# A change to a kernel

A Trainium2 kernel in Tile. Each change is traced through the code before it is run; then its result is given, and at the end why.

## The inputs

From the reference program:

~~~python
kernel_name = 'mk_conv_attn_hybrid_d4_conv_nchw96_3f3673'
~~~

The reference program's inputs, by name, type and shape:

~~~text
x: float32 [4, 96, 64, 64]
L0_conv_Win: float32 [192, 96]
L0_conv_conv_w: float32 [192, 1, 3, 3]
L0_conv_conv_b: float32 [192]
L0_conv_sel_w: float32 [4, 38, 192]
L0_conv_dt_w: float32 [4, 192, 6]
L0_conv_dt_b: float32 [4, 192]
L0_conv_A_logs: float32 [768, 16]
L0_conv_Ds: float32 [768]
L0_conv_ln_g: float32 [192]
L0_conv_ln_b: float32 [192]
L0_conv_Wout: float32 [96, 192]
L1_conv_w1: float32 [576, 96]
L1_conv_g1: float32 [576]
L1_conv_b1: float32 [576]
L1_conv_m1: float32 [576]
L1_conv_v1: float32 [576]
L1_conv_wd: float32 [576, 1, 3, 3]
L1_conv_gd: float32 [576]
L1_conv_bd: float32 [576]
L1_conv_md: float32 [576]
L1_conv_vd: float32 [576]
L1_conv_w2: float32 [96, 576]
L1_conv_g2: float32 [96]
L1_conv_b2: float32 [96]
L1_conv_m2: float32 [96]
L1_conv_v2: float32 [96]
L2_attn_w1: float32 [192, 96]
L2_attn_bn1_gamma: float32 [192]
L2_attn_bn1_beta: float32 [192]
L2_attn_bn1_mean: float32 [192]
L2_attn_bn1_var: float32 [192]
L2_attn_r: float32 [192, 192]
L2_attn_i: float32 [192, 192]
L2_attn_rb: float32 [192]
L2_attn_ib: float32 [192]
L2_attn_w2: float32 [96, 192]
L2_attn_bn2_gamma: float32 [96]
L2_attn_bn2_beta: float32 [96]
L2_attn_bn2_mean: float32 [96]
L2_attn_bn2_var: float32 [96]
L2_ffn_W1: float32 [384, 96]
L2_ffn_b1: float32 [384]
L2_ffn_W2: float32 [96, 384]
L2_ffn_b2: float32 [96]
L3_attn_Wqkv: float32 [96, 288]
L3_attn_bqkv: float32 [288]
L3_attn_Wff: float32 [96, 96]
L3_attn_bff: float32 [96]
L3_ffn_W1: float32 [384, 96]
L3_ffn_b1: float32 [384]
L3_ffn_W2: float32 [96, 384]
L3_ffn_b2: float32 [96]
~~~

## The kernel

This version passes the check below. Parts that the changes do not touch are left out, as marked.

~~~python
from contextlib import ExitStack, nullcontext
from itertools import chain
import numpy as np
import concourse.bass as bass
import concourse.tile as tile
from concourse import mybir
from concourse._compat import with_exitstack
F32 = mybir.dt.float32
F16 = mybir.dt.float16
F8 = mybir.dt.float8e5
AF = mybir.ActivationFunctionType
ALU = mybir.AluOpType
AX = mybir.AxisListType
PSUM = bass.MemoryType.PSUM
B, C, H, W = 4, 96, 64, 64
L = H * W
K, NS, R, DI = 4, 16, 6, 192
NE = R + 2 * NS
HID, NT1 = 576, 5
FF = 4 * C
CH = 512
NCH = L // CH
RPC = CH // W
NTOK = L // 128
NI, NJ = DI // 32, NS // 4
ROWB = 256
# ... lines 27 to 32 stand in the diff
WORK = {"weights": 47.0, "turn": 70.0, "front": 417.0, "conv": 447.0,
        "spectral": 111.2, "layer_2": 231.0, "product": 1.2, "layer_3": 153.6, "layer_3_turn": 223.6}
RATE = 6.0
SHARE = {"pe": (3.0, 3.2), "act": (2.4, 2.8), "dve": (1.5, 2.0)}
NQ, NG, NPAIR = 4, HID // 32, H // 2
COLS = [
    ("convb_a", 1), ("convb_b", 1), ("ds_a", 4), ("ds_b", 4), ("one", 1),
    ("lng_a", 1), ("lng_b", 1), ("lnb_a", 1), ("lnb_b", 1),
    ("gd", 5), ("bd", 5), ("md", 5), ("vd", 5),
# ... lines 42 to 51 left out
CST = [
    ("ident", 128), ("two", 128), ("cen_a", ROWB), ("cen_b", ROWB), ("stack", 32), ("diag", 32), ("grp", C), ("mean_a", C), ("mean_b", C),
    ("cen", 128), ("mean", 128), ("r1", 128), ("r2", 128), ("mask", C),
]
def _offsets(fields):
    at, out = 0, {}
# ... lines 58 to 66 left out
def hybrid_kernel(ctx: ExitStack, tc: tile.TileContext, a: dict):
    pe, ac, dv = ((lambda us, banks=0, ind=False, e=e: (e, us, banks, ind)) for e in ("pe", "act", "dve"))
    wait = lambda n: ("wait", n, 0, False)
    nc = tc.nc
    mm = nc.tensor.matmul
    act = nc.scalar.activation
    load = nc.sync.dma_start
    store = nc.sync.dma_start
    pool = lambda name, bufs=1, **kw: ctx.enter_context(tc.tile_pool(name=name, bufs=bufs, **kw))
# ... lines 76 to 78 left out
    dram2 = pool("dram2", bufs=2, space=bass.MemoryType.DRAM)
    BANKS = {"mm": 3, "da": 4, "y": 1}
    alone = []
    def turns(of):
        of.append(of.pop(0))
        return of[-1]
    def bank(tag="mm", turn=True):
        if alone and tag == "mm" and turn:
            tag = turns(alone)
        if tag == "mm":
            held_banks[0] += 1
        return psum.tile([128, CH], F32, name=f"ps_{tag}", tag=tag, bufs=BANKS[tag])
# ... lines 91 to 101 left out
        at = COL[name].start + i
        return cols[rows, at : at + 1]
    def load_row(out, name):
        load(out, a["rows"][:, ROW[name]].partition_broadcast(out.shape[0]))
        return out
    def rsqrt(out, var):
        act(out, var, AF.Ln, bias=eps[: out.shape[0]])
        act(out, out, AF.Exp, scale=-0.5)
    def batch_norm(s, t, g, b, m, v):
        yield ac(0.4)
        rsqrt(s, v)
        yield dv(0.3)
# ... lines 114 to 139 stand in the diff
        for i in range(sets):
            t = dram1.tile(shape, F32, name=f"{name}{i}")
            if zero is not None:
                zero(t)
            out.append(t)
        return out
    d_delta = [images(f"delta{k}_", [NCH, DI, CH], sets=3) for k in range(K)]
    d_du = [images(f"du{k}_", [NCH, DI, CH], sets=3) for k in range(K)]
    d_bc = [images(f"bc{k}_", [NCH, 2 * NS, CH], sets=3) for k in range(K)]
    d_y = [images(f"y{k}_", [NCH, 256, CH]) for k in range(K)]
    d_yt = images("yt_", [NCH, DI, CH])
    d_skip = images("skip_", [NCH, DI, CH], sets=B)
    d_x1 = images("x1_", [128, H + 2, W + 2], lambda t: store(t, a["padded"]))
    d_x2, d_half, d_x4 = (images(n, [C, L]) for n in ("x2_", "half_", "x4_"))
    def chunk(c):
        return slice(c * CH, (c + 1) * CH)
    def split(t):
        return t.rearrange("p (a b) -> p a b", a=RPC)
    def view(t, o, c):
        if o == 0:
            return split(t[:, chunk(c)])
# ... lines 161 to 175 left out
    wa2 = small.tile([128, 2, C], F32, name="wa2")
# ... lines 177 to 180 left out
    rib = small.tile([128, DI], F32, name="rib")
# ... lines 182 to 185 left out
    ffn = [(small.tile([128, FF], F8, name=f"w1q{n}"), small.tile([128, 3, C], F8, name=f"w2q{n}"),
            small.tile([128, 4], F32, name=f"bq{n}")) for n in range(2)]
    def scratch(t):
        at = 0
        def take(parts, *shape):
            nonlocal at
            n = int(np.prod(shape))
            at += n
            out = t[:parts, at - n : at]
            return out if len(shape) == 1 else out.rearrange("p (a b) -> p a b", b=shape[1])
        return take
    def first_weights():
        take = scratch(big("weights"))
        win = take(128, DI)
        load(win, a["win_t"])
        load_row(taps.rearrange("p t d -> p (t d)"), "convw")
        load(sel, a["sel"])
        load(dtw, a["dtw"])
        load(cst[:, : CS["grp"].start], a["cst"][:, : CS["grp"].start])
        load(cst[:, CS["grp"].stop :], a["cst"][:, CS["grp"].stop :])
# ... lines 206 to 208 left out
        load(pre, a["pre"])
# ... lines 210 to 216 left out
    def later_weights():
        for t, n in ((w1, "w1_t"), (w2, "w2_t"), (wkv, "wkv"), (wq, "wq_t"), (wff, "wff"), (wa2, "wa2_t")):
            load(t, a[n])
        take = scratch(big("weights"))
        wo_a, wo_b = take(128, C), take(64, C)
        load(wo_a, a["wout_t"][0:128])
        load(wo_b, a["wout_t"][128:DI])
# ... lines 224 to 231 left out
        yield dv(0.8)
# ... lines 233 to 236 left out
        for wc, lo in ((wc_a, 0), (wc_b, 128)):
# ... lines 238 to 241 left out
            yield dv(0.3)
            nc.vector.tensor_copy(wc, p[:, :C])
            free()
        yield ac(1.6)
        rsqrt(s1, v1)
        yield ac(0.4)
        rsqrt(v2r, v2r)
        yield dv(0.9)
        nc.vector.tensor_mul(s1, s1, g1)
        yield dv(0.9)
        nc.vector.tensor_mul(t1, m1, s1)
        yield dv(0.9)
        nc.vector.tensor_sub(t1, b1, t1)
        yield dv(1.1)
        nc.vector.tensor_mul(w1[:C], w1[:C], s1[:C])
        nc.vector.tensor_copy(w1[C : C + 1], t1[C : C + 1])
        yield dv(1.1)
# ... lines 259 to 272 left out
        for at in (0, 1):
# ... lines 274 to 277 left out
        for part in range(3):
# ... lines 279 to 303 left out
        for at in (0, 1):
# ... lines 305 to 313 left out
        for n, (w1f, w2f), (wq1, wq2, bq) in zip(("f2", "f3"), floats, ffn):
# ... lines 315 to 323 left out
    def later(out, t, then=None):
        to_store.append((out, t, then))
# ... lines 326 to 331 left out
    def ahead(n, first, items):
        items, got = list(items), []
        for i, item in enumerate(items):
            while len(got) < min(i + 1 + n, len(items)):
                got.append(first(items[len(got)]))
            yield item, got[i]
    def in_turn(items, make, matmuls, take, evict, depth=2, ready=None):
        made = []
        def oldest():
            p, item, at = made.pop(0)
            yield take[:3] + (at,)
            evict(p, item)
            free()
        items, n = iter(items), 0
        while True:
            while ready is not None and not ready(n):
                yield wait(1)
            item = next(items, None)
            if item is None:
                break
            yield make[:3] + (n > 0,)
            p = bank()
            matmuls(p, item)
            made.append((p, item, clock[0]))
            n += 1
            if len(made) == depth:
                yield from oldest()
        while made:
            yield from oldest()
# ... lines 361 to 403 left out
    def input_conv(b, u, c, there, done):
# ... lines 405 to 425 left out
        for e in (0, 1):
            for dup in (0, 64):
                yield ac(0.6)
                act(ub[dup : dup + 64, chunk(c + e)], p[64 * e : 64 * e + 64], AF.Identity,
                    bias=col("convb_b", rows=slice(64 * e, 64 * e + 64)))
        free()
        yield ac(4.8)
        with tc.high_priority():
            cs = slice(c * CH, (c + 2) * CH)
            act(ua[:, cs], ua[:, cs], AF.Silu)
            last = act(ub[:, cs], ub[:, cs], AF.Silu)
# ... lines 437 to 442 left out
    def scan_inputs(b, u, o, c, done):
# ... lines 444 to 451 left out
        mm(p, lhsT=sel[:, o, 0, :], rhs=view(ua, o, c), start=True, stop=False)
        mm(p, lhsT=sel[:, o, 1, :], rhs=view(ub, o, c), start=False, stop=True)
        yield ac(0.7)
        xd = tmp("xd")
        act(xd, p, AF.Identity, bias=col("one"))
# ... lines 457 to 459 left out
        for part in range(3):
# ... lines 461 to 477 left out
            nc.vector.scalar_tensor_tensor(p, p, 0.0, z, ALU.max, ALU.add)
            yield dv(0.85)
            g = tmp("g")
            nc.vector.tensor_mul(split(g), split(p), view(ub if part == 2 else ua, o, c))
            for rows, k, ch in at:
                later(d_du[k][i][c][ch], g[rows])
            yield ac(0.6)
            nc.scalar.copy(z, p)
            free(behind=True)
            for rows, k, ch in at:
                later(d_delta[k][i][c][ch], z[rows])
        traced[b].add((o, c))
    def turn(b):
        im = b % 2
        early = b == B - 1
        while scanned[b] < (2 if early else 3) * NCH:
            yield wait(1)
        parts = [big("ya"), big("yb")]
        for lo in (128, 0) if early else (0, 128):
            for t, k in zip(parts, (1, 3)):
                load(t[:, :L].rearrange("p (c l) -> p c l", c=NCH),
                     d_y[k][im][:, lo : lo + 128, :].rearrange("c p l -> p c l"))
            rows = not (early and lo == 128)
            def fetch(c):
                y, u = (t[:, L + c % 4 * CH : L + c % 4 * CH + CH] for t in parts)
                if rows:
                    load(y, d_y[0][im][c, lo : lo + 128])
                load(u[: min(128, DI - lo)], d_skip[b][c, lo : min(lo + 128, DI)])
                return y, u
            whole = lo == 0
            m, add = (128, const("ident")) if whole else (64, const("two")[:, :64])
            skip = skips[:, 0] if whole else skips[:64, 1, :64]
            def added(p, of):
                c, (y, u) = of
                p = p[:m]
                for n, t in enumerate(parts):
                    rhs = t[:, :L].rearrange("p (w h) -> p h w", h=H)[:, c * RPC : (c + 1) * RPC, :]
                    mm(split(p), lhsT=add, rhs=rhs, start=n == 0, stop=False)
                if rows:
                    mm(p, lhsT=add, rhs=y, start=False, stop=False)
                mm(p, lhsT=skip, rhs=u[: skip.shape[0]], start=False, stop=True)
            def stored(p, of):
                s = tmp("yrow")[:m]
                nc.scalar.copy(s, p[:m])
                later(d_yt[im][of[0]][lo : lo + m], s)
            chunks = ahead(1, fetch, range(NCH))
            ready = (lambda n: scanned[b] >= 2 * NCH + min(n + 2, NCH)) if early and rows else (lambda n: True)
            yield wait(10)
            yield from in_turn(chunks, pe(3.8, 1), added, ac(0.6), stored, ready=ready)
            yield wait(2)
    def scan_outputs(b, done):
        there = lambda c: scanned[b] >= 4 * NCH - c
        def fetch(c):
            out = []
            yt, y0, y2 = (of[b % 2][c] for of in (d_yt, d_y[0], d_y[2]))
            for part in (yt[:128], y2[:128], yt[128:], y2[128:]) + ((y0[128:],) if b == B - 1 else ()):
                s = arrival("ypart")
                load(s[: part.shape[0]], part)
                out.append(s[: part.shape[0]])
            return out
        coming = None
        for c in reversed(range(NCH)):
            while not there(c):
                yield wait(1)
            if coming is None:
                coming = fetch(c)
                yield wait(3)
            parts, coming = coming, None
            y = []
            for name, of in (("ident", parts[:2]), ("two", parts[2:])):
                yield pe(1.8, 1, name == "two")
                p = bank()
                for n, s in enumerate(of):
                    mm(p, lhsT=const(name, slice(0, s.shape[0])), rhs=s, start=n == 0, stop=n == len(of) - 1)
                yield ac(0.6)
                y.append(tmp("yrow"))
                nc.scalar.copy(y[-1], p)
                free()
            x = tmp("xc")
            load(x[:C], a["x"][b][:, chunk(c)])
            if c > 0 and there(c - 1):
                coming = fetch(c - 1)
            yield from output_norm(b, c, x, y)
            yield wait(1)
            done.add(c)
    def output_norm(b, c, x, y):
        im = b % 2
        q = []
        for lo in (0, 128):
# ... lines 567 to 570 left out
            yield ac(0.7)
            s = tmp("sq")
            act(s, p, AF.Square)
            free()
            q.append(s)
# ... lines 576 to 579 left out
        yield ac(1.3)
# ... lines 581 to 587 left out
        yield dv(0.7)
        nc.vector.tensor_mul(po[:C], r[:C], po[:C])
        yield dv(0.75)
        nc.vector.scalar_tensor_tensor(x[:C], po[:C], wout_bias, x[:C], ALU.add, ALU.add)
        free()
        later(d_x1[im][:C, 1 + c * RPC : 1 + (c + 1) * RPC, 1 : W + 1], split(x[:C]))
    def conv_block(b):
        im = b % 2
        held = {"read": 0}
# ... lines 597 to 602 stand in the diff
            held["ring"] = ring
            at = [(held["h"], 8 * 8 * (W + 2) + n * CH) for n in range(3)]
            at += [(held["w"], 6 * NG * 32 + 18 * (W + 2) + n * CH) for n in range(2)]
            held["spare"] = [t[:, lo : lo + CH] for t, lo in at]
            yield dv(0.3)
            for edge in (0, W + 1):
                nc.vector.memset(ring[:, :, :, edge : edge + 1], 0.0)
# ... lines 610 to 621 stand in the diff
                        yield wait(1)
                    yield pe(0.9, 1, True)
                    p = bank()
                    for n in range(4):
                        mm(p[32 * n : 32 * n + 32], lhsT=w1[:, 32 * g : 32 * g + 32], rhs=xin[:, n : n + 15 : 2, 1 : W + 1],
                           start=True, stop=True)
                    yield ac(0.6)
                    h = held["ring"][:, len(ready) % 8]
                    act(h[:, :, 1 : W + 1], split(p), AF.Relu)
                    free()
                    ready.append((h, clock[0]))
        def rows(c):
            h2 = []
            for q, groups in enumerate(quads):
# ... lines 636 to 642 stand in the diff
                    yield pe(2.7, 1, True)
                    p = bank()
                    for dx in range(3):
                        for n, (i, o) in enumerate(where):
                            mm(p[32 * n : 32 * n + 32], lhsT=held["wd"][:, groups[i], o, dx, :],
                               rhs=here[i][:, :, dx : dx + W], start=dx == 0, stop=dx == 2)
                    if out == outs[-1]:
                        held["read"] += len(groups)
                    yield ac(0.8)
                    h = held["spare"][len(h2) // 2] if len(h2) % 2 == 0 else tmp("h2")
                    act(h, p, AF.Relu, bias=td[:, q : q + 1], scale=sd[:, q : q + 1])
                    free()
                    h2.append(h)
            o = [tmp("o"), tmp("o")]
            for out in (0, 1):
# ... lines 658 to 661 left out
                        yield pe(1.8)
                    mm(po[:C], lhsT=w2[:, q, :], rhs=h2[2 * q + out], start=q == 0, stop=False)
                mm(po[:C], lhsT=w2[:, NQ + out, :], rhs=h2[2 * NQ], start=False, stop=True)
                for half in (0, 1):
                    yield dv(0.6)
                    nc.vector.scalar_tensor_tensor(
                        o[half].rearrange("p (r o w) -> p r o w", o=2, w=W)[:C, :, out, :],
                        split(po[:C])[:, 4 * half : 4 * half + 4, :], t2,
# ... lines 670 to 683 stand in the diff
            for _ in range(NCH):
                while not to_norm:
                    yield wait(1)
                x, c = to_norm.pop(0)
                yield from layer_norm(x[:C], xn_rows(c, C), C)
        return [Stage("conv", 4, norms(), scan_outputs(b, done), blocks(), expansions())]
    def layer_norm(x, out, rows=128):
        yield pe(0.9, 1)
        p = bank()
        mm(p, lhsT=const("cen", slice(0, x.shape[0])), rhs=x, start=True, stop=True)
        yield ac(0.7)
        r = tmp("r")
# ... lines 696 to 698 left out
        mm(v, lhsT=const("mean"), rhs=r, start=True, stop=True)
        yield ac(1.3)
        rsqrt(r, v)
        free()
        yield dv(0.85)
        if out.dtype == F8:
# ... lines 705 to 708 left out
    def feed_forward(x, weights):
        wq1, wq2, bq = weights
        xq = tmp("xq", (128, CH), F8)
        yield from layer_norm(x[:C], xq)
        hq = tmp("hq", (128, 3, CH), F8)
        for m in range(3):
            yield pe(0.5, 1, m > 0)
            p = bank()
            mm(p, lhsT=wq1[:, m * 128 : (m + 1) * 128], rhs=xq, start=True, stop=True)
            yield ac(0.65)
            acc = tmp("acc16", (128, CH), F16)
            nc.scalar.copy(acc, p)
            free()
            if alone or m == 1:
                yield dv(0.75)
                nc.vector.tensor_scalar(acc, acc, bq[:, m : m + 1], 0.0, ALU.add, ALU.max)
# ... lines 725 to 731 stand in the diff
                yield ac(0.65)
                nc.scalar.activation(hq[:, m, :], acc, AF.Copy, saturate=False)
        yield pe(1.4, 1)
        p = bank()
        for m in range(3):
            mm(p[:C], lhsT=wq2[:, m, :], rhs=hq[:, m, :], start=m == 0, stop=m == 2)
        yield ac(0.65)
# ... lines 739 to 750 stand in the diff
        mm(p[:C], lhsT=const("ident", slice(0, C))[:, :C], rhs=x[:C], start=False, stop=True)
        yield ac(0.65)
        nc.scalar.copy(x[:C], p[:C])
        free()
    def residual(p, x, bias):
        if alone:
            yield dv(0.75)
            nc.vector.scalar_tensor_tensor(x[:C], p[:C], bias, x[:C], ALU.add, ALU.add)
        else:
            mm(p[:C], lhsT=const("ident", slice(0, C))[:, :C], rhs=x[:C], start=False, stop=True)
            yield ac(0.65)
            act(x[:C], p[:C], AF.Identity, bias=bias)
        free()
    def load_x(src, c):
# ... lines 765 to 795 stand in the diff
                    for s in (0, 64):
# ... lines 797 to 849 stand in the diff
            yield from layer_norm(x[:C], xn_rows(c, C), C)
            kv = [tmp("kv"), tmp("kv")]
            for half, t in enumerate(kv):
                yield pe(0.9, 1, half > 0)
                p = bank()
                for n in (0, 1):
# ... lines 856 to 863 stand in the diff
            for n in range(4):
                of = kv[n // 2][:, 2 * C * (n % 2) : 2 * C * (n % 2) + 2 * C]
                mm(pg[:C, :C], lhsT=of[:, C:], rhs=of[:, :C], start=n == 0, stop=n == 3)
            yield dv(0.2)
            if "vk" not in small_sums:
                small_sums["vk"] = bp.tile([C, C], F32, name="vk", bufs=1)
                nc.vector.tensor_copy(small_sums["vk"], pg[:C, :C])
            else:
                nc.vector.tensor_add(small_sums["vk"], small_sums["vk"], pg[:C, :C])
            free()
        def product():
            vk = small_sums["vk"]
            yield dv(0.2)
            nc.vector.tensor_mul(vk, vk, const("mask", slice(0, C)))
            yield pe(0.3, 1)
            p = bank()
            mm(p[:C, :C], lhsT=vk, rhs=wff, start=True, stop=True)
            yield dv(0.2)
            m1 = tmp("m1")[:C, :C]
            nc.vector.tensor_copy(m1, p[:C, :C])
            free()
            yield pe(0.3, 1)
            p = bank()
            mm(p[: C + 1, :C], lhsT=wq, rhs=m1, start=True, stop=True)
            yield dv(0.2)
            nc.vector.tensor_copy(m2[: C + 1], p[: C + 1, :C])
            free()
        def layer_3(c):
            x = load_x(d_x4[im], c)
            yield wait(3)
            yield pe(1.8, 1)
            p = bank()
            mm(p[:C], lhsT=m2, rhs=xn_rows(c), start=True, stop=bool(alone))
# ... lines 897 to 908 stand in the diff
        u, there, done = [], set(), set()
        def memory():
            u.extend([big("ua")[:, :L], big("ub")[:, :L]])
            if b > 0:
                yield from normalised(b, arriving(b), there)
                return
            chunks = [(c, fetch_image(b, c, tmp)) for c in range(NCH)]
            load(cst[:, CS["grp"]], a["cst"][:, CS["grp"]])
            load(cols, a["cols"])
            first_weights()
            yield from group_norm(b, chunks)
            yield from normalised(b, chunks, there)
        streams = [memory()]
        for c in range(0, NCH, 2):
            streams.append(input_conv(b, u, c, there, done))
            for e in (c, c + 1):
                streams.append(scan_inputs(b, u, 0, e, done))
        streams += [scan_inputs(b, u, 1, c, done) for c in range(NCH)]
        return [Stage("front", 3 if b == 0 else 4, *streams)]
    PASSES = ((0, 1), (2,))
    scanned = [0] * B
    traced = [set() for _ in range(B)]
    def middle(b):
        return ([] if b >= 2 else [Stage("turn", 1, turn(b))]) + conv_block(b)
    def plan():
        stats = (group_norm(b, arriving(b)) for b in range(1, B))
        out = [Stage("weights", 2, later_weights(), *stats)] + front(1) + front(2)
# ... lines 936 to 939 left out
    def scans(stages):
        steps = []
        for b in range(B):
            for k in KORDER[b]:
                for n in range(NCH):
                    steps.append({"b": b, "k": k, "c": NCH - 1 - n if k >= 2 else n, "n": n, "BC": {}, "d": {}, "g": {}})
        units = []
        for number, step in enumerate(steps):
            step["at"] = number % (K * NCH)
            u = 0
            for which, chans in enumerate(PASSES):
                for j in range(NJ):
                    for i in chans:
                        units.append({"step": step, "number": number, "u": u, "j": j, "i": i, "pass": which,
                                      "pool": u in POOL_C})
                        u += 1
        def load_states(step, j):
            t = pair("rep_BC")
            of = d_bc[step["k"]][step["b"] % 3][step["c"], 8 * j : 8 * j + 8].rearrange("(s e) l -> s (e l)", e=2)
            load(t.rearrange("p e l -> p (e l)"), of.unsqueeze(0).to_broadcast([32, 4, 2 * CH]))
            step["BC"][j] = t
        def load_channels(step, i, name):
            t = pair(f"rep_{name}")
            of = (d_delta if name == "d" else d_du)[step["k"]][step["b"] % 3][step["c"], 64 * i : 64 * i + 64]
            load(t.rearrange("p e l -> p (e l)"),
                 of.rearrange("(p e) l -> p (e l)", e=2).unsqueeze(1).to_broadcast([32, 4, 2 * CH]))
            step[name][i] = t
        def need(step):
            while (step["k"] % 2, step["c"]) not in traced[step["b"]]:
# ... lines 969 to 978 left out
        both = lambda t: t.unsqueeze(1).to_broadcast([128, 2, CH])
        def inputs(x):
            x["db"] = pair("db")
            nc.gpsimd.tensor_mul(x["db"], x["step"]["g"][x["i"]], both(x["step"]["BC"][x["j"]][:, 0]))
        def decays(x, last):
            x["da"] = []
            for e in (0, 1):
                if last is not None:
                    keep(last, e)
                av = (x["step"]["k"] * NI + 2 * x["i"] + e) * NJ + x["j"]
                x["da"].append(bank("da"))
                act(x["da"][e], x["step"]["d"][x["i"]][:, e], AF.Exp, scale=aneg[:, av : av + 1])
        def states(x):
            step, u = x["step"], x["u"]
            order = slice(None, None, -1) if step["k"] >= 2 else slice(None)
            x["hc"] = pair("hc")
            x["h"] = [x["hc"][:, e] for e in (0, 1)] if x["pool"] else x["da"]
            for e in (0, 1):
                start = 0.0 if step["n"] == 0 else steps[x["number"] - 1]["last"][:, 2 * u + e : 2 * u + e + 1]
                nc.vector.tensor_tensor_scan(
                    x["h"][e][:, order], x["da"][e][:, order], x["db"][:, e, order], start, ALU.mult, ALU.add
                )
            if not x["pool"]:
                for e in (0, 1):
                    x["made"] = nc.vector.tensor_mul(x["hc"][:, e], x["h"][e], x["step"]["BC"][x["j"]][:, 1])
        def keep(x, e):
            step, u = x["step"], x["u"]
            if step["n"] < NCH - 1:
                if "last" not in step:
                    step["last"] = sp.tile([128, NI * NJ], F32, name="state")
                end = 0 if step["k"] >= 2 else CH - 1
                to = step["last"][:, 2 * u : 2 * u + 2]
                if not x["pool"]:
                    nc.scalar.copy(to[:, e : e + 1], x["h"][e][:, end : end + 1])
                elif e == 0:
                    nc.gpsimd.tensor_copy(to, x["hc"][:, :, end])
        def product(x):
            x["made"] = nc.gpsimd.tensor_mul(x["hc"], x["hc"], both(x["step"]["BC"][x["j"]][:, 1]))
        due = {}
        for at in range(1, len(units), 2):
            group = units[at - 1 : at + 1]
            when = at + 2
            due.setdefault(when, []).append(group)
        def sums(group):
            step, first, last = group[0]["step"], group[0]["j"] == 0, group[1]["j"] == NJ - 1
            if first:
# ... lines 1025 to 1027 left out
            for m in (1, 0):
                x = group[m]
                for e in (1, 0):
                    q = 2 * m + e
                    done = mm(y[32 * q : 32 * q + 32], lhsT=const("stack"), rhs=x["hc"][:, e],
                              start=first or (x["pass"] == 0 and x["j"] == 0), stop=last or (x["pass"] == 0 and x["j"] == NJ - 1))
                    if made is None:
                        made = group[0]["made"]
                        tc.add_manual_dep(done.ins, made.ins.name, mybir.DependencyInfo(
# ... lines 1037 to 1039 left out
            if last:
# ... lines 1041 to 1043 left out
                for m in (0, 1):
                    at = 128 * group[0]["pass"] + 64 * m
                    later(to[at : at + 64].rearrange("(p e) l -> e p l", e=2), yt[64 * m : 64 * m + 64],
# ... lines 1047 to 1049 left out
        behind = middle(B - 1)
# ... lines 1051 to 1057 left out
        for slot in range(len(units) + 6):
            clock[0] = slot
            x = units[slot] if slot < len(units) else None
            if x is not None:
                if x["u"] == 0:
                    last = len(units) - NCH * PC
                    if slot < last:
                        rate = max(RATE, sum(s.work for s in stages if s not in behind) / (last - slot))
# ... lines 1066 to 1076 left out
            if 0 < slot <= len(units):
                if units[slot - 1]["pool"]:
                    product(units[slot - 1])
            if slot + 2 < len(units):
                inputs(units[slot + 2])
            if x is not None:
                states(x)
            for group in due.get(slot, ()):
# ... lines 1085 to 1091 left out
            while owed > 0.0:
                did = advance(stages)
                if did is None:
# ... lines 1095 to 1098 left out
    room = {e: most for e, (_, most) in SHARE.items()}
    class Stage:
        def __init__(self, name, width, *streams):
            self.name, self.width, self.waiting = name, width, list(streams)
            self.work = WORK[name]
            self.active = []
        def fill(self):
            if to_store:
                return True
            while self.waiting and len(self.active) < self.width:
                stream = {"steps": self.waiting.pop(0), "was": "wait", "at": clock[0]}
                stream["next"] = next(stream["steps"], None)
                if stream["next"] is not None:
                    self.active.append(stream)
            return bool(self.active)
        def step(self, stream):
            engine, us, _, _ = stream["next"]
            stream["was"], stream["next"] = engine, next(stream["steps"], None)
            stream["at"] = clock[0]
            if stream["next"] is None:
                self.active.remove(stream)
            if engine == "wait":
                return 0.0
            self.work = max(self.work - us, 0.0)
            return us
    def fits(stream):
        engine, us, banks, ind = stream["next"]
        if engine == "wait":
            return clock[0] >= stream["at"] + us
        was, at = stream["was"], stream["at"]
        if type(ind) is int:
# ... lines 1130 to 1134 left out
    def advance(stages):
        while stages and not stages[0].fill():
            stages.pop(0)
        if stages:
            banks_left = BANKS["mm"] - held_banks[0]
            for stream in stages[0].active:
                engine, us, banks, _ = stream["next"]
# ... lines 1142 to 1150 left out
    def force(stages):
        while not stages[0].fill():
            stages.pop(0)
        active = stages[0].active
        flush()
        for n, stream in enumerate(active):
            if not stream["next"][2] or clock[0] < 0 or alone or held_banks[0] + stream["next"][2] <= BANKS["mm"]:
                active.append(active.pop(n))
                stages[0].step(stream)
                break
        flush()
    stages = front(0)
    while not traced[0].issuperset([(0, 0), (0, 1)]):
        force(stages)
# ... lines 1165 to 1171 stand in the diff
            force(stages)
        else:
            stages.pop(0)
def _constants():
    f = np.float32
    i64 = np.arange(64)
    def pack(fields, width, values):
        out = np.zeros((128, width), f)
        for name, v in values.items():
            s = fields[name]
            out[: v.shape[0], s] = v
# ... lines 1183 to 1186 left out
    r1 = np.block([[c, -s], [s, c]])
    r2 = np.block([[c, s], [-s, c]])
    padded = np.zeros((128, H + 2, W + 2), f)
    padded[C, 1:-1, 1:-1] = 1.0
    wide = np.pad(cen, ((0, 0), (0, ROWB - DI)))
    cst = pack(CS, NCS, {
# ... lines 1193 to 1197 left out
        "r1": r1, "r2": r2, "mask": np.kron(np.eye(6), np.full((16, 16), 0.25)),
# ... lines 1199 to 1201 left out
    etab = np.concatenate([np.concatenate([c, -s], 2), np.concatenate([s, c], 2)], 0)
    gtab = np.concatenate([c, -s], 0)
    return {"cst": cst, "etab": etab.astype(f), "gtab": gtab.astype(f), "zeros": np.zeros((64, L), f), "padded": padded}
def _layout(v):
    def column(x):
        x = np.asarray(x)
        x = x.reshape(x.shape[0], -1)
        return np.pad(x, ((0, 128 - x.shape[0]), (0, 0)))
    def tiles(x, n):
        x = np.asarray(x)
        x = np.pad(x, [(0, n * 128 - x.shape[0])] + [(0, 0)] * (x.ndim - 1))
        return np.moveaxis(x.reshape(n, 128, *x.shape[1:]), 0, 1)
    def rows128(x, first=0):
        return np.pad(x, [(first, 128 - first - x.shape[0])] + [(0, 0)] * (x.ndim - 1))
# ... lines 1216 to 1222 left out
    one = np.zeros(128, np.float32)
    one[[38, 102]] = 1.0
    wd = np.zeros((4, 32, NG, 2, 3), np.float32)
# ... lines 1226 to 1228 left out
    cols = {
        "convb_a": l0["conv_b"][:128], "convb_b": np.tile(l0["conv_b"][128:], 2), "one": one,
# ... lines 1231 to 1245 left out
    rows = {
# ... lines 1247 to 1249 left out
        "rd": np.diagonal(l2["r"]), "id": np.diagonal(l2["i"]),
# ... lines 1251 to 1255 left out
    sel = np.zeros((128, 2, 2, 128), np.float32)
    dtw = np.zeros((128, K, DI), np.float32)
    for k in range(K):
        at = 64 * (k // 2)
# ... lines 1260 to 1263 left out
    out = {
        "x": np.asarray(v["x"]).reshape(B, C, L),
        "cols": np.concatenate([column(cols[n]) for n, _ in COLS], 1),
        "pre": np.concatenate([column(cols[n]) for n, _ in PREP], 1),
        "rows": np.concatenate([np.asarray(rows[n]).reshape(1, -1) for n, _ in ROWS], 1),
# ... lines 1269 to 1273 left out
        "rib": np.stack([l2["rb"], l2["ib"]]),
        "wkv": rows128(np.concatenate([wqkv[:, C:], bqkv[None, C:]], 0)),
        "wq_t": np.concatenate([wqkv[:, :C], bqkv[None, :C]], 0).T,
        "wff": l3["Wff"],
    }
    for n, w in ff.items():
        out[f"{n}_w1_t"] = rows128(w["W1"].T)
        out[f"{n}_w2_t"] = tiles(w["W2"].T, 3)
    out.update(_constants())
    return {k: np.ascontiguousarray(x) for k, x in out.items()}
def kernel(**inputs):
# ... lines 1285 to 1291 stand in the diff
    }
    a["out"] = nc.dram_tensor("out", (B, C, L), F32, kind="ExternalOutput").ap()
    with tile.TileContext(nc) as tc:
        hybrid_kernel(tc, a)
    r = run_bass_kernel_spmd(nc, [{f"in_{n}": x for n, x in arrays.items()}], core_ids=[0])
    return r.results[0]["out"].reshape(B, C, H, W)
~~~

## The check

Each version is built for the chip and then run in the instruction-level simulator with its race detector on. The run must end, and the outputs must be finite and agree with the reference within bounds. A version can fail by a data race, a semaphore race, a deadlock, NaN or inf, wrong values, a read of memory that it has not written, or a refusal by the build. The simulator fills memory that was never written with NaN and refuses most reads of bytes that still belong to an earlier tile. Tile gives a tile its slot at its first write; tiles of one tag take their slots in the order in which the code first writes them, while other ready work may be reordered; a deadlock over slots is found when the kernel is built.

## Change 1, to the kernel above

~~~diff
--- before.py
+++ after.py
@@ -27,6 +27,7 @@
 KORDER = [(0, 1, 3, 2)] * (B - 1) + [(1, 3, 0, 2)]
 SCAN = {"rep_d": 3, "rep_g": 3, "rep_BC": 5, "db": 3, "hc": 5}
 POOL_C = (1, 3, 6, 8, 10)
+LAST = {"tab": 24, "more": 6}
 TMP, IN = 10, 5
 PC = NI * NJ // 2
 PAIRS = K * NCH * PC
@@ -114,26 +115,33 @@
         nc.vector.tensor_mul(s, s, g)
         nc.vector.tensor_mul(t, m, s)
         nc.vector.tensor_sub(t, b, t)
-    sp = pool("scan", bufs=2)
     bp = pool("beside", bufs=2)
+    scan_room = ExitStack()
+    sp = scan_room.enter_context(tc.tile_pool(name="scan", bufs=2))
+    last_room = []
     xp = small.tile([128, H + 2, W + 2], F32, name="xp")
     nc.gpsimd.memset(xp, 0.0)
     nc.gpsimd.memset(xp[C : C + 1], 1.0)
     xn = xp[:, 1 : H + 1, 1 : W + 1]
     def xn_rows(c, rows=128):
         return xn[:rows, c * RPC : (c + 1) * RPC, :]
+    thirds = ["last", "beside", "beside"]
     def big(name):
+        if last_room and turns(thirds) == "last":
+            return last_room[0].tile([128, 6144], F32, name=name, tag="big", bufs=1)
         return bp.tile([128, 6144], F32, name=name, tag="big", bufs=2)
     def pair(tag):
         return sp.tile([128, 2, CH], F32, name=tag, tag=tag, bufs=SCAN[tag])
     spare = []
     def tmp(name, shape=(128, CH), dtype=F32):
-        if alone and dtype == F32:
+        if last_room and dtype == F32:
             tag = turns(spare)
-            if tag in SCAN:
-                return pair(tag)[:, 0, : shape[1]]
+            if tag in LAST:
+                return last_room[0].tile([128, CH], F32, name=name, tag=tag, bufs=LAST[tag])[:, : shape[1]]
         return bp.tile(list(shape), dtype, name=name, tag="tmp", bufs=TMP)
     def arrival(name):
+        if "tab" in spare or (last_room and name == "tab"):
+            return last_room[0].tile([128, CH], F32, name=name, tag="tab", bufs=LAST["tab"])
         return bp.tile([128, CH], F32, name=name, tag="in", bufs=IN)
     def images(name, shape, zero=None, sets=2):
         out = []
@@ -597,6 +605,7 @@
         quads = [list(range(q, min(q + 4, NG))) for q in range(0, NG, 4)]
         def memory():
             held["w"], held["h"] = big("wd"), big("h1")
+            held["xin"] = {}
             load(held["w"][:, : 6 * NG * 32].rearrange("p (g m) -> p g m", m=32), diags)
             ring = held["h"][:, : 8 * 8 * (W + 2)].rearrange("p (s r w) -> p s r w", s=8, r=8)
             held["wd"] = held["w"][:, : 6 * NG * 32].rearrange("p (g o x m) -> p g o x m", g=NG, o=2, x=3)
@@ -610,12 +619,15 @@
         def expansions():
             yield from memory()
             for c in reversed(range(NCH // 2)):
-                while max(2 * c - 1, 0) not in done or held.get("xin") is not None:
+                while max(2 * c - 1, 0) not in done or len(held["xin"]) > (1 if last_room else 0):
                     yield wait(1)
                 at = 6 * NG * 32
-                xin = held["w"][:, at : at + 18 * (W + 2)].rearrange("p (r w) -> p r w", r=18)
+                if last_room:
+                    xin = last_room[0].tile([128, 18 * (W + 2)], F32, name="xin", tag="xin", bufs=2)
+                else:
+                    xin = held["w"][:, at : at + 18 * (W + 2)]
+                xin = held["xin"][c] = xin.rearrange("p (r w) -> p r w", r=18)
                 load(xin, d_x1[im][:, 16 * c : 16 * c + 18, :])
-                held["xin"] = xin
                 yield wait(3)
                 for g in range(NG):
                     while len(ready) - held["read"] == 8:
@@ -636,7 +648,7 @@
                 first = held["read"]
                 while len(ready) < first + len(groups) or (ready[first + len(groups) - 1][1] == clock[0] and not alone):
                     yield wait(1)
-                xin, here = held["xin"], [h for h, _ in ready[first : first + len(groups)]]
+                xin, here = held["xin"][c], [h for h, _ in ready[first : first + len(groups)]]
                 outs = (0, 1) if len(groups) == 4 else (0,)
                 for out in outs:
                     where = [(i, out) for i in range(4)] if len(groups) == 4 else [(i, o) for o in (0, 1) for i in (0, 1)]
@@ -670,14 +682,14 @@
                         xin[:C, 8 * half + 1 + out : 8 * half + 8 + out : 2, 1 : W + 1], ALU.add, ALU.add,
                     )
                 free()
-            held["xin"] = None
+            held["xin"].pop(c)
             for half in (0, 1):
                 later(d_x2[im][:C, chunk(2 * c + half)], o[half][:C])
                 to_norm.append((o[half], 2 * c + half))
         done, to_norm, ready = set(), [], []
         def blocks():
             for c in reversed(range(NCH // 2)):
-                while held.get("xin") is None:
+                while c not in held.get("xin", ()):
                     yield wait(1)
                 yield from rows(c)
         def norms():
@@ -725,7 +737,7 @@
             else:
                 yield ac(0.65)
                 act(acc, acc, AF.Relu, bias=bq[:, m : m + 1])
-            if alone and m == 1:
+            if alone:
                 yield dv(0.75)
                 nc.vector.tensor_copy(hq[:, m, :], acc, saturate=False)
             else:
@@ -739,12 +751,14 @@
         acc = tmp("acc16", (128, CH), F16)
         nc.scalar.copy(acc[:C], p[:C])
         free()
-        yield ac(0.65)
-        act(acc[:C], acc[:C], AF.Identity, bias=bq[:C, 3:4])
         if alone:
+            yield dv(0.4)
+            nc.vector.tensor_scalar(acc[:C], acc[:C], bq[:C, 3:4], None, ALU.add)
             yield dv(0.9)
             nc.vector.tensor_add(x[:C], x[:C], acc[:C])
             return
+        yield ac(0.65)
+        act(acc[:C], acc[:C], AF.Identity, bias=bq[:C, 3:4])
         yield pe(1.4, 1)
         p = bank()
         mm(p[:C], lhsT=ident16, rhs=acc[:C], start=True, stop=False)
@@ -765,31 +779,43 @@
         x = arrival("xc")
         load(x[:C], src[:C, chunk(c)])
         return x
+    def copied(n, out, of):
+        if last_room and n % 2:
+            nc.vector.tensor_copy(out, of)
+        else:
+            nc.scalar.copy(out, of)
+    tabs = {}
+    def tables(name, per, n):
+        def table(g):
+            t = arrival("tab")
+            load(t, a[name][:, g * per : g * per + per, :])
+            return t.rearrange("p (a b) -> p a b", a=per)
+        if not last_room:
+            return ahead(2, table, range(n))
+        if name not in tabs:
+            tabs[name] = [(g, table(g)) for g in range(n)]
+        return iter(tabs[name])
     def spectral(b, hh):
         im = b % 2
         tok = xn.rearrange("p a b -> p b a")
         hs = slice(hh * C, (hh + 1) * C)
-        d = big("d").rearrange("p (h n) -> p h n", h=C)
+        at = {}
         def times(p, g):
             for e in range(4):
                 for s in (0, 64):
                     mm(p[s : s + 64, e * C : (e + 1) * C], lhsT=tok[:, g * 4 + e, :], rhs=wa1[:, hs],
                        start=True, stop=True)
         def diagonal(p, g):
+            d = at["d"]
             nc.vector.scalar_tensor_tensor(
                 d[:, :, g * 4 : g * 4 + 4].rearrange("p h n -> p n h"),
                 p[:, : 4 * C].rearrange("p (n h) -> p n h", n=4), 0.0,
                 rdid[:, hs].unsqueeze(1).to_broadcast([128, 4, C]), ALU.max, ALU.mult,
             )
             if g == 0:
-                for at in (0, 64):
-                    one = d[at : at + 1, :, 0]
-                    nc.vector.tensor_add(one, one, rib[at : at + 1, hs])
-        yield from in_turn(range(16), pe(0.7, 1), times, dv(0.8), diagonal)
-        def table(name, g, n):
-            t = arrival("tab").rearrange("p (a b) -> p a b", a=n)
-            load(t, a[name][:, g * n : g * n + n, :])
-            return t
+                for row in (0, 64):
+                    one = d[row : row + 1, :, 0]
+                    nc.vector.tensor_add(one, one, rib[row : row + 1, hs])
         def transform(of, r):
             def product(p, g):
                 for e in range(8):
@@ -797,53 +823,68 @@
                         mm(p[s : s + 64, e * 64 : (e + 1) * 64], lhsT=of[:, g * 8 + e, :],
                            rhs=const(r)[:, s : s + 64], start=True, stop=True)
             return product
-        tables = ahead(2, lambda g: table("etab", g, 4), range(16))
-        first = next(tables)
-        z = big("z").rearrange("p (k h) -> p k h", k=64)
-        yield from in_turn(
-            range(C // 8), pe(0.7, 1), transform(d, "r1"), ac(1.1),
-            lambda p, g: nc.scalar.copy(z[:, :, g * 8 : g * 8 + 8], p.rearrange("p (h k) -> p k h", h=8)))
-        f = big("f").rearrange("p (h k) -> p h k", h=C)
-        def twiddled(p, of):
-            g, tab = of
-            for e in range(4):
-                mm(p[:, e * C : (e + 1) * C], lhsT=tab[:, e, :], rhs=z[:, g * 4 + e, :], start=True, stop=True)
-        yield from in_turn(
-            chain([first], tables), pe(0.7, 1), twiddled, ac(0.9),
-            lambda p, of: act(f[:, :, of[0] * 4 : of[0] * 4 + 4].rearrange("p h k -> p k h"),
-                              p[:, : 4 * C].rearrange("p (k h) -> p k h", k=4), AF.Relu))
-        tables = ahead(2, lambda g: table("gtab", g, 8), range(8))
-        first = next(tables)
-        v = big("v").rearrange("p (n h) -> p n h", n=64)
-        yield from in_turn(
-            range(C // 8), pe(0.7, 1), transform(f, "r2"), ac(1.1),
-            lambda p, g: nc.scalar.copy(v[:, :, g * 8 : g * 8 + 8].rearrange("p n h -> p h n"),
-                                        p.rearrange("p (h n) -> p h n", h=8)))
-        yf = big("y")[:, :L]
-        y = yf.rearrange("p (a b) -> p a b", a=64)
-        load(yf[C:], a["zeros"][: 128 - C])
-        def back(p, of):
-            g, tab = of
-            for e in range(8):
-                mm(p[:C, e * 64 : (e + 1) * 64], lhsT=v[:, g * 8 + e, :], rhs=tab[:, e, :], start=True, stop=True)
-        yield from in_turn(
-            chain([first], tables), pe(1.2, 1), back, ac(1.1),
-            lambda p, of: nc.scalar.copy(y[:C, :, of[0] * 8 : of[0] * 8 + 8].rearrange("p a b -> p b a"),
-                                         p[:C].rearrange("p (b a) -> p b a", b=8)))
-        halves_of[b] = yf
-        if hh == 0:
-            later(d_half[im], yf[:C])
+        def multiplied():
+            at["d"] = big("d").rearrange("p (h n) -> p h n", h=C)
+            yield from in_turn(range(16), pe(0.7, 1), times, dv(0.8), diagonal)
+        def turned():
+            at["e"] = tables("etab", 4, 16)
+            at["first"] = next(at["e"])
+            z = at["z"] = big("z").rearrange("p (k h) -> p k h", k=64)
+            yield from in_turn(
+                range(C // 8), pe(0.7, 1), transform(at["d"], "r1"), ac(1.1),
+                lambda p, g: copied(g, z[:, :, g * 8 : g * 8 + 8], p.rearrange("p (h k) -> p k h", h=8)))
+        def twiddled():
+            z = at["z"]
+            f = at["f"] = big("f").rearrange("p (h k) -> p h k", h=C)
+            def product(p, of):
+                g, tab = of
+                for e in range(4):
+                    mm(p[:, e * C : (e + 1) * C], lhsT=tab[:, e, :], rhs=z[:, g * 4 + e, :], start=True, stop=True)
+            def rectified(p, of):
+                out = f[:, :, of[0] * 4 : of[0] * 4 + 4].rearrange("p h k -> p k h")
+                p = p[:, : 4 * C].rearrange("p (k h) -> p k h", k=4)
+                if last_room and of[0] % 2:
+                    nc.vector.tensor_scalar(out, p, 0.0, None, ALU.max)
+                else:
+                    act(out, p, AF.Relu)
+            yield from in_turn(chain([at["first"]], at["e"]), pe(0.7, 1), product, ac(0.9), rectified)
+        def turned_back():
+            at["g"] = tables("gtab", 8, 8)
+            at["first"] = next(at["g"])
+            v = at["v"] = big("v").rearrange("p (n h) -> p n h", n=64)
+            yield from in_turn(
+                range(C // 8), pe(0.7, 1), transform(at["f"], "r2"), ac(1.1),
+                lambda p, g: copied(g, v[:, :, g * 8 : g * 8 + 8].rearrange("p n h -> p h n"),
+                                    p.rearrange("p (h n) -> p h n", h=8)))
+        def summed():
+            v = at["v"]
+            yf = big("y")[:, :L]
+            y = yf.rearrange("p (a b) -> p a b", a=64)
+            load(yf[C:], a["zeros"][: 128 - C])
+            def back(p, of):
+                g, tab = of
+                for e in range(8):
+                    mm(p[:C, e * 64 : (e + 1) * 64], lhsT=v[:, g * 8 + e, :], rhs=tab[:, e, :], start=True, stop=True)
+            yield from in_turn(
+                chain([at["first"]], at["g"]), pe(1.2, 1), back, ac(1.1),
+                lambda p, of: copied(of[0], y[:C, :, of[0] * 8 : of[0] * 8 + 8].rearrange("p a b -> p b a"),
+                                     p[:C].rearrange("p (b a) -> p b a", b=8)))
+            halves_of[b, hh] = yf
+            if hh == 0 and not last_room:
+                later(d_half[im], yf[:C])
+        return [multiplied(), turned(), twiddled(), turned_back(), summed()]
     halves_of = {}
     def layers_2_and_3(b):
         im = b % 2
         small_sums = {}
         def layer_2(c):
-            x, first = load_x(d_x2[im], c), load_x(d_half[im], c)
+            x = load_x(d_x2[im], c)
+            first = halves_of[b, 0][:, chunk(c)] if alone else load_x(d_half[im], c)
             yield wait(3)
             yield pe(2.7, 1)
             p = bank()
             mm(p[:C], lhsT=wa2[:C, 0, :], rhs=first[:C], start=True, stop=False)
-            mm(p[:C], lhsT=wa2[:, 1, :], rhs=halves_of[b][:, chunk(c)], start=False, stop=bool(alone))
+            mm(p[:C], lhsT=wa2[:, 1, :], rhs=halves_of[b, 1][:, chunk(c)], start=False, stop=bool(alone))
             yield from residual(p, x, ta2)
             yield from feed_forward(x, ffn[0])
             later(d_x4[im][:C, chunk(c)], x[:C])
@@ -856,8 +897,12 @@
                     for e in (0, 1):
                         mm(p[64 * e : 64 * e + 64, 2 * C * n : 2 * C * n + 2 * C],
                            lhsT=xn[:, c * RPC + 4 * half + 2 * n + e, :], rhs=wkv, start=True, stop=True)
-                yield ac(0.6)
-                nc.scalar.copy(t[:, : 4 * C], p[:, : 4 * C])
+                if alone:
+                    yield dv(0.6)
+                    nc.vector.tensor_copy(t[:, : 4 * C], p[:, : 4 * C])
+                else:
+                    yield ac(0.6)
+                    nc.scalar.copy(t[:, : 4 * C], p[:, : 4 * C])
                 free()
             yield pe(0.9, 1)
             pg = bank()
@@ -897,12 +942,20 @@
             yield from residual(p, x, col("bff", rows=slice(0, C)))
             yield from feed_forward(x, ffn[1])
             later(a["out"][b][:, chunk(c)], x[:C])
-        return [
-            Stage("spectral", 1, spectral(b, 0)),
-            Stage("spectral", 1, spectral(b, 1)),
-            Stage("layer_2", 3, *(layer_2(c) for c in range(NCH))),
+        halves = [spectral(b, 0), spectral(b, 1)]
+        if b == B - 1:
+            def both():
+                for parts in zip(*halves):
+                    for part in parts:
+                        yield from part
+                spare[:] = ["tab", "tab", "more"]
+            spectra = [Stage("spectral", 1, both())]
+        else:
+            spectra = [Stage("spectral", 1, chain(*parts)) for parts in halves]
+        return spectra + [
+            Stage("layer_2", 4 if b == B - 1 else 3, *(layer_2(c) for c in range(NCH))),
             Stage("product", 1, product()),
-            Stage("layer_3", 3, *(layer_3(c) for c in range(NCH))) if b not in (1, 2) else
+            Stage("layer_3", 4 if b == B - 1 else 3, *(layer_3(c) for c in range(NCH))) if b not in (1, 2) else
             Stage("layer_3_turn", 4, turn(b + 1), *(layer_3(c) for c in range(NCH))),
         ]
     def front(b):
@@ -1165,7 +1218,9 @@
     with tc.manual_schedule(engines={nc.tensor.engine, nc.scalar.engine, nc.vector.engine, nc.gpsimd.engine, nc.sync.engine}):
         scans(stages)
     alone += ["mm", "da", "da", "mm", "mm", "da", "da", "y"]
-    spare += ["tmp", "rep_d", "tmp", "rep_BC", "tmp", "hc"]
+    scan_room.close()
+    last_room.append(pool("last"))
+    spare += ["tmp", "more"]
     stages += layers_2_and_3(B - 1)
     while stages:
         if stages[0].fill():
@@ -1285,7 +1340,7 @@
     import concourse.bacc as bacc
     from concourse.bass_utils import run_bass_kernel_spmd
     arrays = _layout(inputs)
-    nc = bacc.Bacc("TRN2", target_bir_lowering=False, num_devices=1)
+    nc = bacc.Bacc("TRN2", target_bir_lowering=False, num_devices=1, dynamic_dma_scratch_size=1024)
     a = {
         n: nc.dram_tensor(f"in_{n}", x.shape, mybir.dt.from_np(x.dtype), kind="ExternalInput").ap()
         for n, x in arrays.items()
~~~

### Trace

1. The hunks in order.
- `LAST` adds tags `tab` (24) and `more` (6).
- `sp` moves to its own `scan_room`, opened after `bp`. `big`, `tmp` and `arrival` gain branches into `last_room[0]`.
- Conv: `held["xin"]` becomes a dict keyed by `c`, and a pool tag `xin` has 2 buffers.
- Feed-forward: some ACT work moves to DVE when `alone`.
- `copied`, `tables` and `tabs` are new. `spectral` returns five generators.
- `halves_of` is keyed `(b, hh)`; for the last image `d_half` is skipped.
- The kv copy moves to DVE when `alone`.
- The last image interleaves both halves, with stage widths 4.
- `scan_room.close()`, then `pool("last")`. The DMA scratch becomes 1024.

2. Pool lifetime. Does the new pool overlap live scan tiles? `scans(stages)` returns before `scan_room.close()`, and it runs `len(units) + 6` slots, so every sum is traced before the close. The old `tmp` handed out `pair(tag)` tiles after that point; the new one no longer does. `sp` is entered after `bp`, so the close takes the later of the two, and no printed line opens a pool between. Bytes that `last` takes over were read by traced instructions, which Tile orders. No printed user of `sp` remains after the close.

3. Space. The scan pool held 19 pairs of 4096 B, 77824, plus 2 state tiles of 96 B and 2 `yt` tiles of 2048 B. `last` holds big 24576 + tab 49152 + more 12288 + xin 2·18·66·4 = 9504, which is 95520 B. Growth is about 13.4 KB. The Trainium skill gives a 16 KiB DMA scratch out of 224 KiB, used for SWDGE descriptors; setting it to 1024 returns 15360 B. The net need falls by about 1.9 KB. Many `small` tiles are left out, so the total cannot be formed. The printed DMAs go through `nc.sync`, which needs no SWDGE ring. The total stays open.

4. `big` rotation. `turns(thirds)` gives last, beside, beside, and from z1 on each call reuses the buffer of three calls earlier, since the other `beside` slot is still held then. The zip order is d0 d1 z0 z1 f0 f1 v0 v1 y0 y1. z1 reuses d0, whose last reader is `turned` of half 0, traced before. f0 reuses d1 (read by `turned` of half 1), f1 reuses z0, v0 reuses z1, v1 reuses f0, y0 reuses f1. Last, y1 reuses v0, read by `summed` of half 0, which is complete in the trace. If `wd` and `h1` came after `last_room`, the phase would shift but the distance of three would remain. y0 and y1 both stay live; no later `big` call exists for the last image, since `turn` is attached to layer 3 only for `b in (1, 2)`.

5. Tables. With `last_room`, the first `tables("etab", 4, 16)` loads 16 tiles, and `tables("gtab", 8, 8)` loads 8: exactly 24 `tab` slots. Half 1 takes `iter(tabs[name])`, the same tiles. Would an extra `tab` allocation block? `"tab"` enters `spare` only after both halves, by `spare[:] = ["tab", "tab", "more"]`, and before that `arrival` reaches it only for `name == "tab"`. Each tile is 512 wide: 4·128 and 8·64. Later tiles wait on table readers that depend on none of them.

6. `xin`. First trip c=3: `held["xin"]` is set to `{}` in `memory()`, which `expansions` runs first; `blocks` tolerates its absence by `held.get("xin", ())`. With `last_room`, a second entry is admitted while the first is in use; a third needs length at most 1, so `held["xin"].pop(c)` has been traced after the last residual read. In the old region, length 0 is demanded, as one buffer requires. At the switch an old view in `held["w"]` and a new tile differ in bytes.

Does running ahead mix the ring? `ready` is appended in chunk order, `rows` indexes by `held["read"]`, and `len(ready) - held["read"] == 8` blocks overwriting. Chunk 2's groups follow chunk 3's 18, so the first index of chunk 2 is 18. The last trip, c=0, asks for `max(-1, 0)`, chunk 0. The dependency on stored `d_x1` is still gated by `done`, and `force` calls `flush()` around each step.

7. Conv temporaries. `spare` is tmp, more: 16 slots. `rows` takes four `h2` and two `o`; output norm takes x, two y and two sq. Half of each falls on `more`, about 3 or 4 live of 6. The `o` tiles outlive `rows` only until a short layer norm. No own successor lies six `more` allocations ahead.

8. Width 4, tag `tmp`. Only `xq`, `hq` and `acc16` use it now. In lockstep the first writes go xq 0–3, acc 4–7, hq 8–11, acc 12–15, acc 16–19, final acc 20–23. Even if slots were strictly rotated over 10, write 10 needs xq0, whose last matmul needs only a bank; write 18 needs hq0, finished after write 16. Neither waits on a later one.

9. Width 4, `tab` and PSUM. Per stream: x by `arrival`, then roughly six F32 temporaries, two thirds on `tab`: about 5. Four streams give about 20 in the life of one x, below 24. Lines 705–708 may add one; still about 23. Banks: `alone` has eight turns over eight banks. `layer_norm` takes `p`, then `v` two steps on; three other streams allocate at most six between, so `v` is no later than seventh after `p`, and the eighth would be the first to need its bank. `force` steps strictly round robin when `alone`.

10. Moved reads. `first = halves_of[b, 0][:, chunk(c)] if alone` reads y0, written on rows `:C` by `back`; rows `C:` come from `a["zeros"]`, and the matmul takes `first[:C]`. `halves_of[b, 1]` is written for every image. Could image 2's layer 2 run under `alone`? Its stages stand ahead of `behind`, and the rate is set to finish them before the scans end; lines there (1051–1057) are left out.

11. Operands. `nc.vector.tensor_scalar(out, p, 0.0, None, ALU.max)` reads one PSUM tensor and writes SBUF, which the Trainium skill allows. The F16 add with a [P, 1] F32 scalar is elementwise. The FP8 `tensor_copy` on DVE already existed for `m == 1`. `copied` writes alternate groups from two engines into disjoint slices, reading separate banks. Closures: `at` is now a dict, and the loop name `at` became `row`, so nothing is shadowed.

12. Weighing. No certain fault was found. First by time would be a build refusal for space, with the total not formed; next a slot cycle in `tab`, counted below its 24. The riskiest new access is layer 2's direct read of y0, closed by the rotation of three and by the absence of any later `big`. The forecast is a pass.

Verdict before the run: it passes the check (chance of passing: 79 in 100).

### Result

The version passed the check. It also gave the right result on a Trainium2 chip.

## Why change 1 passed

A near version deadlocked:

~~~text
DeadlockException: Deadlock detected!
Tile tab_44497 (needed by I-44498, InstDMACopy from kernel.py::791) is waiting for a slot of tag 'in' of pool 'beside' (bufs=5); all of that tag's slots are held by tab_44487, tab_44489, tab_44491, tab_44493, tab_44495.
If the tiles on a line above must be live at the same time, raise bufs= for their tag or give some of them another tag.
  line 1349, in kernel: with tile.TileContext(nc) as tc:
~~~

From that version to this one:

~~~diff
--- before.py
+++ after.py
@@ -141,5 +141,5 @@
         return bp.tile(list(shape), dtype, name=name, tag="tmp", bufs=TMP)
     def arrival(name):
-        if "tab" in spare:
+        if "tab" in spare or (last_room and name == "tab"):
             return last_room[0].tile([128, CH], F32, name=name, tag="tab", bufs=LAST["tab"])
         return bp.tile([128, CH], F32, name=name, tag="in", bufs=IN)
~~~

The weak place is `tabs[name] = [(g, table(g)) for g in range(n)]`. With `last_room` set, it loads all 16 `etab` tiles before any `twiddled` matmul, and both spectral halves read them. None can be released until half 1 has used it.

The line that keeps this right is `if "tab" in spare or (last_room and name == "tab"):`. It routes the loads to tag `tab`, whose 24 slots exactly hold 16 `etab` and 8 `gtab` tiles.

Without the second clause, `"tab" in spare` is still false. `spare` is then `["tmp", "more"]`, and `both()` sets `["tab", "tab", "more"]` only after both halves. The loads fall to tag `in` of `beside`, with `IN` = 5. The message shows this: five `tab` tiles hold `in`, and tab_44497, likely the sixth `etab` table, waits.

Likely cycle: that load waits for the first table's release, which needs half 1's `twiddled` matmul. `both()` traces that after half 0's `twiddled`, which needs every table and takes the PSUM slots first. The slot shortage is the message's; the shared cache and the order are read from the code.

With `ahead(2, ...)` for the other images, tables come two ahead and each is dropped after its own group's matmuls, so five slots suffice there.

The trace in hindsight. Step 5 decided it: 16 + 8 tables fill `LAST["tab"]` = 24, and `arrival` reaches that tag by `name == "tab"` before `spare` changes. The last step ranked a slot cycle in `tab` second, behind space, and named the y0 read as the riskiest access; the near run shows that the table routing was one clause away from a deadlock.

Step 9 is false in "roughly six F32 temporaries". The printed layer 2 path takes four: two `r` and two `kv`. With x, that is about 3.7 `tab` tiles per stream and about 15 for four streams, not 20. Its margin still rested partly on lines left out.

Step 3's total was left open; the build settles it. Step 9's two-step gap from `p` to `v` and step 10's stage order rested on left-out lines; this run raised no fault there.

To carry over. When a change turns streamed table loads into a cache that two later passes share, count all tiles live at once, and check which tag the loads take at that moment, before any later switch of the routing list.
